# A change to a kernel

A Trainium2 kernel in raw Bass. Each change is traced through the code before it is run; then its result is given, and at the end why.

## The inputs

The reference program's inputs, by name, type and shape:

~~~text
x: float32 [2048, 256]
adj: float32 [2048, 2048]
L0_gnn_W_sa: float32 [256, 256]
L0_gnn_a_sa: float32 [1, 512]
L0_gnn_W_gcnb: float32 [256, 256]
L0_gnn_b_gcnb: float32 [256]
L0_gnn_Wa: float32 [1, 512]
L0_gnn_ba: float32 [1]
L0_gnn_Wb: float32 [1, 512]
L0_gnn_bb: float32 [1]
L0_ffn_ln1_g: float32 [256]
L0_ffn_ln1_b: float32 [256]
L0_ffn_ln2_g: float32 [256]
L0_ffn_ln2_b: float32 [256]
L0_ffn_wq: float32 [256, 256]
L0_ffn_bq: float32 [256]
L0_ffn_wk: float32 [256, 256]
L0_ffn_bk: float32 [256]
L0_ffn_wv: float32 [256, 256]
L0_ffn_bv: float32 [256]
L0_ffn_wo: float32 [256, 256]
L0_ffn_bo: float32 [256]
L0_ffn_router_w: float32 [256, 8]
L0_ffn_router_b: float32 [8]
L0_ffn_w1: float32 [8, 256, 1024]
L0_ffn_b1: float32 [8, 1024]
L0_ffn_w2: float32 [8, 1024, 256]
L0_ffn_b2: float32 [8, 256]
~~~

## The kernel

This version passes the check below. Parts that the changes do not touch are left out, as marked.

~~~python
from contextlib import ExitStack
import concourse.bass as bass
from concourse import mybir
ALU = mybir.AluOpType
ACT = mybir.ActivationFunctionType
AX = mybir.AxisListType
F32 = mybir.dt.float32
F16 = mybir.dt.float16
U32 = mybir.dt.uint32
P = 128
N, D = 2048, 256
T, KT = N // P, D // P
HEADS, DK = 8, 32
FF, EXPERTS, TOPK = 1024, 8, 2
FT = FF // P
CAP = -(-N * 16 // (10 * EXPERTS))
SLOTS = EXPERTS * CAP
WSCALE = 64.0
ESCALE = 1024.0
SKIP = 2 * 4096
EPS = 1e-5
LEAK = 0.01
SCALE = 1.0 / float(DK) ** 0.5
QC = 512
PAIR = 2
BANK = 512
HROWS = 3 * DK
def gnn_moe_kernel(nc: bass.Bass, x, adj, W_sa, a_sa, W_gcnb, b_gcnb, Wa, ba, Wb, bb,
                   ln1_g, ln1_b, ln2_g, ln2_b, wq, bq, wk, bk, wv, bv, wo, bo,
                   router_w, router_b, w1, b1, w2, b2, out):
    with ExitStack() as ctx:
        def sb(name, shape, dt=F32):
            return ctx.enter_context(nc.sbuf_tensor(name, shape, dt))
        def sem(name):
            return ctx.enter_context(nc.semaphore(name))
        moe_in = nc.dram_tensor("moe_in", (SLOTS + 1, D), F32, kind="Internal").ap()
        moe_x = nc.dram_tensor("moe_x", (SLOTS + 1, D + 1), F32, kind="Internal").ap()
        XI = sb("XI", [P, T, D + 2])
        X, token = XI[:, :, 0:D], XI[:, :, D:D + 1].bitcast(U32)
        Z = sb("Z", [P, T, D])
        T3 = sb("T3", [P, KT * N])
        R1 = sb("R1", [P, 16384])
        R2 = sb("R2", [P, 12736])
        xT = T3[:, :].rearrange("p (k n) -> p k n", k=KT)
        zT = T3[:, :].bitcast(F16).rearrange("p (s k n) -> p s k n", s=2, k=KT)
        adj_rows = R1[:, :].rearrange("p (b i n) -> p b i n", b=4, i=PAIR)
        stacks = R1[:, :].bitcast(F16).rearrange("p (s h n) -> p s h n", s=2, h=HEADS)
        q_stack, k_stack = stacks[:, 0], stacks[:, 1]
        NB = R1[:, 0:T * D].rearrange("p (t d) -> p t d", t=T)
        w_land = [R1[:, 8192 + b * 4096:8192 + (b + 1) * 4096] for b in range(2)]
        w_split = [R1[:, o:o + 4096].bitcast(F16).rearrange("p (s n) -> p s n", s=2) for o in (4096, 0)]
        w1_of = [w[:, :, 0:2048].rearrange("p s (k f) -> p s k f", k=KT) for w in w_split]
        w2_of = [w[:, :, 2048:4096].rearrange("p s (f d) -> p s f d", f=FT) for w in w_split]
        HW = D + 2
        GW = D + 2
        H = R2[:, 0:T * HW].bitcast(F16).rearrange("p (s t d) -> p s t d", s=2, t=T)
        o = T * HW
        G = R2[:, o:o + T * GW].bitcast(F16).rearrange("p (s t d) -> p s t d", s=2, t=T)
# ... lines 59 to 63 left out
        xb = R2[:, o:o + PAIR * GW].rearrange("p (i d) -> p i d", i=PAIR)
        assert o + PAIR * GW <= 12736
        V = R2[:, 0:T * D].rearrange("p (t d) -> p t d", t=T)
        PTK = 4
        PT = R2[:, 4096:4096 + PTK * 4 * QC].rearrange("p (s n) -> p s n", s=PTK)
        parts = [R2[:, o:o + 2048].bitcast(F16).rearrange("p (s n) -> p s n", s=2) for o in (4096, 6144, 8192, 10240)]
        N2 = R1[:, 0:T * D].rearrange("p (t d) -> p t d", t=T)
        HIDN = FT * CAP
# ... lines 72 to 81 left out
        WA, WB = D + 2, D + 4
        WG = sb("WG", [P, KT, WA + WB])
        wqkvo = sb("wqkvo", [P, 4, KT, D])
        rw = sb("rw", [P, KT, EXPERTS])
        rows = sb("rows", [P, 5, D])
        rb_bc = sb("rb_bc", [P, EXPERTS])
        gate_b = sb("gate_b", [P, 2])
        cols = sb("cols", [P, 6, KT])
# ... lines 90 to 108 left out
        W = scratch[:, 0:2048].rearrange("p (b n) -> p b n", b=4)
        E16 = scratch[:, 2048:3584].bitcast(F16).rearrange("p (b s n) -> p b s n", b=3, s=2)
        Ab = scratch[:, 3584:4352].bitcast(F16).rearrange("p (b n) -> p b n", b=3)
        gv = scratch[:, 4352:5888].rearrange("p (i s n) -> p i s n", i=PAIR, s=3)
# ... lines 113 to 125 left out
        def piece(at, words):
            return small[:, at * P:at * P + words]
# ... lines 128 to 142 left out
        wide = [ctx.enter_context(nc.psum_tensor(f"wide{i}", [P, 2 * BANK], F32)) for i in range(2)]
        B = [wide[i // 2][:, i % 2 * BANK:(i % 2 + 1) * BANK] for i in range(4)]
        B += [ctx.enter_context(nc.psum_tensor(f"B{i}", [P, BANK], F32))[:, :] for i in range(4, 8)]
        x_in = [sem(f"x_in{i}") for i in range(4)]
        adj_in = [sem(f"adj_in{i}") for i in range(4)]
        gnn_w_in, block_w_in, bias_in, experts_b_in = sem("gnn_w_in"), sem("block_w_in"), sem("bias_in"), sem("experts_b_in")
# ... lines 149 to 156 left out
        turned = sem("turned")
        turned_kept = sem("turned_kept")
        z_lo = sem("z_lo")
# ... lines 160 to 167 left out
        adjT_done = sem("adjT_done")
# ... lines 169 to 174 left out
        e_lo = sem("e_lo")
        neg_sr_made = sem("neg_sr_made")
        gnn_mm = sem("gnn_mm")
        gate_v = sem("gate_v")
        gate_e = sem("gate_e")
        gnn_v = sem("gnn_v")
        gnn_e = sem("gnn_e")
        gnn_read_act = sem("gnn_read_act")
        gnn_read_dve = sem("gnn_read_dve")
        gnn_half = sem("gnn_half")
        x1_made = sem("x1_made")
        qk_done = sem("qk_done")
        qk_hi = sem("qk_hi")
        qk_lo = sem("qk_lo")
        qk_kept = sem("qk_kept")
        qk_lo2 = sem("qk_lo2")
        v_copied = sem("v_copied")
        stacked = [sem(f"stacked{i}") for i in range(5)]
        v_done = sem("v_done")
# ... lines 194 to 244 left out
        CH = T // PAIR
        JP = T // 2
        UNITS = (HEADS // 4) * (N // QC)
        POOL_KT = (0, 1, 2, 3, 4, 6, 8, 9, 12, 13)
        PE_KT = (5, 7, 10, 11, 14, 15)
        POOL_OPS = len(POOL_KT) - 1
        STEPS = 4 * T
        PAIRS = 32
        RING = [("scores", i) for i in range(PAIRS)]
        for h in range(4):
            RING.insert(min(8 * (h + 1) + 2 + h, PAIRS + h), ("row", h))
        RING_STEPS = (1, 1, 4, 6, 7, 8, 9, 13, 13, 17, 18, 21, 22, 25, 25, 29, 29, 32, 34, 36, 36, 38, 39, 40,
                      42, 45, 45, 48, 49, 51, 51, 53, 53, 57, 57, 62)
        assert len(RING_STEPS) == len(RING)
        def ring_at(n):
            return [k for k in range(len(RING)) if RING_STEPS[k] == n]
        def ring_readers(u, k):
            if k < 2:
                u, k = u - 1, k + len(RING)
            if u < 0:
                return None
            kind, i = RING[k - 2]
            return (kind, PAIRS * u + i + 1) if kind == "scores" else (kind, 4 * u + i + 1)
        QK_JOBS = [(0, 0, 0)] + [(1, 0, c) for c in range(4)] + [(0, 0, c) for c in range(1, 4)]
        QK_JOBS += [(1, 1, c) for c in range(4)] + [(0, 1, c) for c in range(4)]
        STACKS = ((0, 0, 0, 1, 1), (1, 0, 0, 4, 5), (0, 0, 1, 4, 8), (1, 1, 0, 4, 12), (0, 1, 0, 4, 16))
        def part_of(s, g):
            return parts[2 * g + 1 - s]
        V_EARLY = T // 2
        SIDE_JOBS = [("v", t) for t in range(V_EARLY, T)] + [("qk", m) for m in range(8, 16)]
        def side_jobs(k):
            return [SIDE_JOBS[k // 2]] if k % 2 == 0 and k // 2 < len(SIDE_JOBS) else []
        TC = QC // P
        CHUNKS = N // QC
        def stage_of(n, first):
            c = (n - first) // 14
            return c if n >= first and (n - first) % 14 == 0 and c < CHUNKS - 1 else None
        WO_STEP, STATS_STEP, NORM_STEP, TURN_STEP, ROUTER_STEP, TOP_STEP, POS_STEP, SLOT_STEP = 2, 6, 10, 22, 25, 28, 31, 34
# ... lines 283 to 285 left out
        def column(v):
            return v.rearrange("(k p) -> p k", p=P)
# ... lines 288 to 291 left out
                def load_x(i):
                    sp.dma_start(X[:, 4 * i:4 * i + 4, :], xv[:, 4 * i:4 * i + 4, :]).then_inc(x_in[i], 16)
# ... lines 294 to 348 left out
                def load_w(e):
                    sp.dma_start(w_land[e % 2][:, 0:2048].rearrange("p (k f) -> p k f", k=KT),
                                 w1[e].rearrange("(k p) f -> p k f", p=P)).then_inc(w_in[e % 2], 16)
                    sp.dma_start(w_land[e % 2][:, 2048:4096].rearrange("p (f d) -> p f d", f=FT),
                                 w2[e].rearrange("(f p) d -> p f d", p=P)).then_inc(w_in[e % 2], 16)
                def load_xe(e):
                    r = 1 + e * CAP
                    sp.dma_start(xrow[e % 2][:, 0:full, :],
                                 moe_in[r:r + full * P].rearrange("(t p) d -> p t d", p=P)).then_inc(xe_in[e % 2], 16)
                    sp.dma_start(xrow[e % 2][0:rest, full, :], moe_in[r + full * P:r + CAP]).then_inc(xe_in[e % 2], 16)
                def load_xslot(e):
                    if e >= 2:
                        sp.wait_ge(y_out[e % 2], 16 * 4 * (e // 2))
                    r = 1 + e * CAP
                    sp.dma_start(xslot[e % 2][:, 0:full, :],
                                 moe_x[r:r + full * P].rearrange("(t p) d -> p t d", p=P)).then_inc(xs_in[e % 2], 16)
                    sp.dma_start(xslot[e % 2][0:rest, full, :], moe_x[r + full * P:r + CAP]).then_inc(xs_in[e % 2], 16)
# ... lines 366 to 394 left out
        def _(pool):
            nc.gpsimd.memset(identf[:, :], 0.0).then_inc(pool_step, 1)
            nc.gpsimd.memset(tri16[:, :], 1.0).then_inc(pool_step, 1)
            nc.gpsimd.memset(zeros[:, :], 0.0).then_inc(const_made, 1)
            nc.gpsimd.memset(ones16[:, :], 1.0).then_inc(const_made, 1)
            nc.gpsimd.memset(onesf[:, :], 1.0).then_inc(const_made, 1)
            nc.gpsimd.memset(half[:, :], -0.5).then_inc(const_made, 1)
            nc.gpsimd.iota(eid[:, :], [[1, EXPERTS]], base=0, channel_multiplier=0,
                           allow_small_or_imprecise_dtypes=True).then_inc(const_made, 1)
            nc.gpsimd.iota(eoff[:, :], [[CAP, EXPERTS]], base=0, channel_multiplier=0,
                           allow_small_or_imprecise_dtypes=True).then_inc(const_made, 1)
            nc.gpsimd.iota(token, [[P, T], [0, 1]], base=0, channel_multiplier=1).then_inc(const_made, 1)
            nc.gpsimd.iota(blank[:, D:D + 1].bitcast(U32), [[0, 1]], base=SKIP, channel_multiplier=0).then_inc(const_made, 1)
            pool.wait_ge(pool_step, 2)
            nc.gpsimd.affine_select(out=identf[:, :], in_=identf[:, :], compare_op=ALU.not_equal, fill=1.0,
                                    base=0, pattern=[[-1, P]], channel_multiplier=1).then_inc(pool_step, 1)
            nc.gpsimd.affine_select(out=tri16[:, :], in_=tri16[:, :], compare_op=ALU.is_ge, fill=0.0,
                                    base=0, pattern=[[1, P]], channel_multiplier=-1).then_inc(const_made, 1)
            pool.wait_ge(pool_step, 3)
            nc.gpsimd.tensor_copy(ident16[:, :], identf[:, :]).then_inc(const_made, 1)
            pool.wait_ge(const_made, 10)
            n_var = [0]
            def inv_std(t0, t1):
                n_var[0] += 1
                pool.wait_ge(var_made, n_var[0])
                nc.gpsimd.tensor_tensor(rstd[:, t0:t1], veps[:, t0:t1], half[:, t0:t1], ALU.pow).then_inc(rstd_made, 1)
            for i in range(4):
                inv_std(4 * i, 4 * i + 4)
            def add_s(n):
                c, jp = n // JP, n % JP
                if n >= 4:
                    pool.wait_ge(e_lo, n - 3)
                nc.gpsimd.tensor_tensor(
                    W[:, n % 4, :].rearrange("p (j i) -> p j i", j=2),
                    neg_sl[:, c * PAIR * P:(c + 1) * PAIR * P].unsqueeze(1).to_broadcast((P, 2, PAIR * P)),
                    neg_sr[:, 2 * jp:2 * jp + 2].unsqueeze(2).to_broadcast((P, 2, PAIR * P)), ALU.add).then_inc(s_made, 1)
            def add_gnn(c):
                t0 = c * PAIR
                pool.wait_ge(gnn_e, c + 1)
                nc.gpsimd.tensor_scalar(gv[:, :, 2, :], gv[:, :, 2, :], 0.5, 0.5, ALU.mult, ALU.add).then_inc(gnn_half, 1)
                pool.wait_ge(gnn_half, c + 1)
                nc.gpsimd.tensor_tensor(X[:, t0:t0 + PAIR, :], X[:, t0:t0 + PAIR, :], gv[:, :, 2, :], ALU.add).then_inc(x1_made, 1)
            pool.wait_ge(neg_sr_made, 1)
            pool.wait_ge(sl_kept, 4)
            for n in range(CH * JP):
                add_s(n)
                if n % JP == 5 and n > JP:
                    add_gnn(n // JP - 1)
                if n % JP == 6 and n > JP:
                    inv_std((n // JP - 1) * PAIR, n // JP * PAIR)
                if n % JP == 1 and n > 2 * JP:
                    inv_std((n // JP - 2) * PAIR, (n // JP - 1) * PAIR)
            inv_std((CH - 2) * PAIR, (CH - 1) * PAIR)
            add_gnn(CH - 1)
            inv_std(T - PAIR, T)
            inv_std(T - PAIR, T)
            def add_bv(t):
                pool.wait_ge(v_copied, t + 1)
                nc.gpsimd.tensor_tensor(V[:, t, :], V[:, t, :], rows[:, 1, :], ALU.add).then_inc(v_kept, 1)
            pool.wait_ge(bias_in, 192)
            for t in range(V_EARLY):
                add_bv(t)
            for kind, m in SIDE_JOBS:
                if kind == "v":
                    add_bv(m)
                else:
                    s, g, c = QK_JOBS[m]
                    pool.wait_ge(qk_kept, m - 7)
                    cs = slice(c * QC, (c + 1) * QC)
                    nc.gpsimd.tensor_tensor(part_of(s, g)[:, 1, cs], qk32[:, m % 2, :], part_of(s, g)[:, 0, cs],
                                            ALU.subtract).then_inc(qk_lo2, 1)
            for u in range(UNITS - 1):
                for i in range(1, len(POOL_KT)):
                    kt = POOL_KT[i]
                    first = i == 1
                    if first and u > 0:
                        pool.wait_ge(den_done, u)
                    else:
                        pool.wait_ge(pool_summed, u * POOL_OPS + i - 1)
                    pool.wait_ge(p_made, STEPS * u + 4 * kt + 4)
                    nc.gpsimd.tensor_tensor(pool_sum, PT[:, POOL_KT[0] % PTK, :] if first else pool_sum,
                                            PT[:, kt % PTK, :], ALU.add).then_inc(pool_summed, 1)
            def finish_h2(c):
                inv_std(c * TC, (c + 1) * TC)
                if c == CHUNKS - 1:
                    return
                pool.wait_ge(normed, (c + 1) * TC)
                for t in range(c * TC, (c + 1) * TC):
                    nc.gpsimd.tensor_tensor(X[:, t, :], X[:, t, :], Z[:, t, :], ALU.add).then_inc(x12_pool, 1)
                pool.wait_ge(x12_pool, (c + 1) * TC)
                for t in range(c * TC, (c + 1) * TC):
                    nc.gpsimd.tensor_tensor(Z[:, t, :], N2[:, t, :], rows[:, 3, :], ALU.mult).then_inc(pool_step, 1)
                pool.wait_ge(pool_step, 3 + (c + 1) * TC)
                for t in range(c * TC, (c + 1) * TC):
                    nc.gpsimd.tensor_tensor(Z[:, t, :], Z[:, t, :], rows[:, 4, :], ALU.add).then_inc(h2_pool, 1)
            def scatter(c):
                pool.wait_ge(slots_made, c + 1)
                if c < CHUNKS - 1:
                    pool.wait_ge(h2_pool, (c + 1) * TC)
                else:
                    pool.wait_ge(h2_dve, TC)
                for t in range(c * TC, (c + 1) * TC):
                    pool.indirect_dma_start(moe_in[:, :], bass.IndirectOffsetOnAxis(ap=slot_s[:, t:t + 1], axis=0),
                                            Z[:, t, :], None, bounds_check=SLOTS, oob_is_err=False).then_inc(scattered[c], 16)
# ... lines 499 to 518 left out
        def _(pe):
# ... lines 520 to 522 left out
            def turn_rows(src, ready0, c):
                pe.wait_ge(rows_ready, ready0 + 4 * (c + 1))
                for k in range(KT):
                    i = turn_n[0]
                    if i >= 2:
                        pe.wait_ge(turned_kept, i - 1)
                        pe.wait_ge(z_lo, min(i - 1, 8))
                    for j in range(4):
                        ins = nc.tensor.transpose(B[i % 2][:, j * P:(j + 1) * P],
                                                  src[:, 4 * c + j, k * P:(k + 1) * P], identf[:, :])
                    ins.then_inc(turned, 1)
                    turn_n[0] += 1
            PARTS = ((0, 0), (0, 1), (1, 0))
            def project(t):
                pe.wait_ge(turned_kept, 2 * (t // 4 + 1))
                pe.wait_ge(z_lo, 2 * (t // 4 + 1))
                if t >= 2:
                    pe.wait_ge(proj_act, 2 * (t - 1))
                    pe.wait_ge(proj_dve, t - 1)
                for lo, hi, b in ((0, WA, 2 + t % 2), (WA, WA + WB, 4 + t % 2)):
                    for n, (a, q) in enumerate(PARTS):
                        for k in range(KT):
                            ins = mm(B[b][:, 0:hi - lo], zT[:, a, k, t * P:(t + 1) * P], WG16[:, q, k, lo:hi],
                                     start=(n == 0 and k == 0), stop=(n == 2 and k == KT - 1))
                ins.then_inc(proj_done, 1)
# ... lines 548 to 564 left out
            def turn_adj(c, jp):
                n = c * JP + jp
                if jp == 0:
                    pe.wait_ge(adj_in[c % 4], 16 * (c // 4 + 1))
                if n >= 4:
                    pe.wait_ge(adjT_kept, n - 3)
                    pe.wait_ge(e_masked, n - 3)
                for j in range(2):
                    for i in range(PAIR):
                        ins = nc.tensor.transpose(B[n % 4][:, (j * PAIR + i) * P:(j * PAIR + i + 1) * P],
                                                  adj_rows[:, c % 4, i, (2 * jp + j) * P:(2 * jp + j + 1) * P], identf[:, :])
                ins.then_inc(adjT_done, 1)
            pe.wait_ge(proj_dve, T)
            pe.wait_ge(proj_act, 2 * T)
# ... lines 579 to 581 left out
            for c in range(CH):
                for jp in range(JP):
# ... lines 584 to 586 left out
                    if jp == 0 and c > 0:
                        pe.wait_ge(gnn_read_act, c * PAIR)
                        pe.wait_ge(gnn_read_dve, c * PAIR)
                    pe.wait_ge(adjT_kept, n + 1)
                    pe.wait_ge(e_hi, n + 1)
                    pe.wait_ge(e_lo, n + 1)
                    for j in range(2):
                        jt = 2 * jp + j
                        for i in range(PAIR):
                            a = (j * PAIR + i) * P
                            mm(B[6 + i][:, 0:GW], Ab[:, n % 3, a:a + P], G[:, 0, jt, :], start=(jt == 0), stop=False)
                            mm(B[6 + i][:, 0:GW], Ab[:, n % 3, a:a + P], G[:, 1, jt, :], start=False, stop=(jt == T - 1))
                            for k, (r, q) in enumerate(((0, 0), (0, 1), (1, 0))):
                                ins = mm(B[4 + i][:, 0:D + 1], E16[:, n % 3, r, a:a + P], H[:, q, jt, 0:D + 1],
                                         start=(jt == 0 and k == 0), stop=(jt == T - 1 and k == 2))
                    ins.then_inc(gnn_mm, 1)
            for c in range(4):
                turn_rows(NB, T, c)
            pe.wait_ge(block_w_in, 80)
            pe.wait_ge(gnn_read_act, CH * PAIR)
            pe.wait_ge(gnn_read_dve, CH * PAIR)
            def make_qk(m):
                s, g, c = QK_JOBS[m]
                if m < 8:
                    pe.wait_ge(turned_kept, 8 + 2 * (c + 1))
                if m >= 2:
                    pe.wait_ge(qk_hi, m - 1)
                    if m < 10:
                        pe.wait_ge(qk_lo, m - 1)
                    else:
                        pe.wait_ge(qk_kept, m - 9)
                for k in range(KT):
                    ins = mm(B[4 + m % 2], wqkvo[:, s, k, g * P:(g + 1) * P], xT[:, k, c * QC:(c + 1) * QC],
                             start=(k == 0), stop=(k == KT - 1))
                ins.then_inc(qk_done, 1)
            def make_v(t):
                if t >= 2:
                    pe.wait_ge(v_copied, t - 1)
                for k in range(KT):
                    ins = mm(B[6 + t % 2][:, 0:D], xT[:, k, t * P:(t + 1) * P], wqkvo[:, 2, k, :],
                             start=(k == 0), stop=(k == KT - 1))
                ins.then_inc(v_done, 1)
            for m in range(8):
                make_qk(m)
            for t in range(V_EARLY):
                make_v(t)
            NC = N // QC
            def make_max(u, k):
                g, c = u // NC, u % NC
                kind, i = RING[k]
                reader = ring_readers(u, k)
                if reader is not None:
                    pe.wait_ge(max_read if reader[0] == "scores" else max_placed, reader[1])
                if kind == "scores":
                    h, qt, part = i // 8, i // 2 % 4, i % 2
# ... lines 642 to 653 left out
            def scores(u, n):
                g, c = u // NC, u % NC
                kt, h = n // 4, n % 4
                m = STEPS * u + n
                if m >= 2:
                    pe.wait_ge(p_made, m - 1)
                mm(B[4 + m % 2], k_stack[0:HROWS + 1, 4 * g + h, kt * P:(kt + 1) * P],
                   q_stack[0:HROWS + 1, 4 * g + h, c * QC:(c + 1) * QC], start=True, stop=True).then_inc(s_mm, 1)
            def sum_rows(src, first, last):
                for h in range(4):
                    ins = mm(B[7][h * DK:(h + 1) * DK, :], onesf[:, :], src[:, h * QC:(h + 1) * QC], start=first, stop=last)
                return ins
# ... lines 666 to 678 left out
            def sum_p(u):
                if u == UNITS - 1:
                    pe.wait_ge(dve_summed, POOL_OPS)
                else:
                    pe.wait_ge(pool_summed, (u + 1) * POOL_OPS)
                sum_rows(pool_sum, False, True).then_inc(den_done, 1)
            def make_wo(t):
                pe.wait_ge(ctx_kept, UNITS - CHUNKS + t // TC + 1)
                if t >= 2:
                    pe.wait_ge(x2_made, t - 1)
                for k in range(KT):
                    ins = mm(B[t % 2][:, 0:D], xT[:, k, t * P:(t + 1) * P], wqkvo[:, 3, k, :],
                             start=(k == 0), stop=(k == KT - 1))
                ins.then_inc(wo_done, 1)
            def turn_h2(c):
                pe.wait_ge(normed, (c + 1) * TC)
                if c > 0:
                    pe.wait_ge(lg_read, c)
                    pe.wait_ge(pos_read, 2 * c)
                for k in range(KT):
                    for j in range(TC):
                        ins = nc.tensor.transpose(B[2 + k][:, j * P:(j + 1) * P],
                                                  N2[:, c * TC + j, k * P:(k + 1) * P], identf[:, :])
                    ins.then_inc(turned, 1)
            def make_logits(c):
                pe.wait_ge(turned_kept, 16 + KT * (c + 1))
                for j in range(TC):
                    t = c * TC + j
                    for k in range(KT):
                        ins = mm(B[2][:, j * EXPERTS:(j + 1) * EXPERTS], xT[:, k, t * P:(t + 1) * P], rw[:, k, :],
                                 start=(k == 0), stop=(k == KT - 1))
                ins.then_inc(lg_done, 1)
            def make_pos(c):
                pe.wait_ge(sel_made, c + 1)
                ts = slice(c * TC, (c + 1) * TC)
                mm(B[3][:, 0:TC * EXPERTS], tri16[:, :], sel16[:, ts, :].rearrange("p t e -> p (t e)"), start=True, stop=False)
                mm(B[3][:, 0:TC * EXPERTS], ones16[:, :], pre16[:, ts, :].rearrange("p t e -> p (t e)"),
                   start=False, stop=True).then_inc(pos_done, 1)
            def make_end(c):
                for j in range(TC):
                    make_wo(c * TC + j)
                turn_h2(c)
                make_logits(c)
                make_pos(c)
# ... lines 723 to 762 left out
            def turn_xe(e):
                pe.wait_ge(xe_in[e % 2], 32 * (e // 2 + 1))
                for k in range(KT):
                    if e > 0:
                        pe.wait_ge(xe_lo, 2 * (e - 1) + k + 1)
                    for i, r in enumerate(tile_rows):
                        ins = nc.tensor.transpose(B[k][:, i * P:i * P + r], xrow[e % 2][0:r, i, k * P:(k + 1) * P],
                                                  identf[0:r, 0:r])
                    ins.then_inc(xe_turned, 1)
            def turn_y(e, i):
                pe.wait_ge(f2_kept, 2 * (e + 1))
                m, r = 4 * e + i, tile_rows[i]
                if m >= 2:
                    pe.wait_ge(y_kept, m - 1)
                for d in range(KT):
                    ins = nc.tensor.transpose(B[6 + m % 2][0:r, d * P:(d + 1) * P], yT[:, d, i * P:i * P + r], identf[:, :])
                ins.then_inc(y_turned, 1)
# ... lines 780 to 811 left out
        def _(act):
            act_n = [0]
            def link(ins):
                act_n[0] += 1
                ins.then_inc(act_step, 1)
                act.wait_ge(act_step, act_n[0])
            A = nc.scalar.activation
            def high_z(c):
                for i in range(2 * c, 2 * c + 2):
                    act.wait_ge(turned, i + 1)
                    A(zT[:, 0, i % 2, c * BANK:(c + 1) * BANK], B[i % 2][:, :], ACT.Copy).then_inc(turned_kept, 1)
            def keep_projection(t):
                act.wait_ge(proj_done, t + 1)
                A(H[:, 0, t, 0:D], B[2 + t % 2][:, 0:D], ACT.Copy, scale=1.0 / WSCALE).then_inc(proj_act, 1)
                A(G[:, 0, t, :], B[4 + t % 2][:, 0:GW], ACT.Copy, scale=1.0 / WSCALE).then_inc(proj_act, 1)
# ... lines 827 to 829 left out
            A(WG16[:, 0], WG[:, :, :], ACT.Copy, scale=WSCALE).then_inc(wg_hi, 1)
            A(wsl16[:, 0], wsl_bc, ACT.Copy, scale=WSCALE).then_inc(wg_hi, 1)
            for t in range(T):
                keep_projection(t)
                if t in (3, 7):
                    high_z(t // 4 + 2)
            for c in range(4):
                act.wait_ge(sl_done, c + 1)
                A(neg_sl[:, c * BANK:(c + 1) * BANK], B[6 + c % 2][:, :], ACT.Copy, scale=-1.0 / WSCALE).then_inc(sl_kept, 1)
            def read_sums(c):
                act.wait_ge(gnn_mm, (c + 1) * JP)
                if c > 0:
                    act.wait_ge(gnn_v, c)
                for i in range(PAIR):
                    A(xa[:, i, 0:D + 1], B[4 + i][:, 0:D + 1], ACT.Copy).then_inc(gnn_read_act, 1)
            def tanh_gates(c):
                act.wait_ge(gate_v, c + 1)
                A(gt[:, :, 2:4], gt[:, :, 0:2], ACT.Tanh, scale=0.5).then_inc(gate_e, 1)
            def tanh_gnn(c):
                act.wait_ge(gnn_v, c + 1)
                A(gv[:, :, 2, :], gv[:, :, 1, :], ACT.Tanh, scale=0.5).then_inc(gnn_e, 1)
            def exp_e(n):
                act.wait_ge(logit_made, n + 1)
                A(W[:, n % 4, :], W[:, n % 4, :], ACT.Exp).then_inc(e_made, 1)
            def keep_adj(n):
                act.wait_ge(adjT_done, n + 1)
                if n >= 3:
                    act.wait_ge(gnn_mm, n - 2)
                A(Ab[:, n % 3, :], B[n % 4][:, :], ACT.Copy).then_inc(adjT_kept, 1)
            def high_e(n):
                act.wait_ge(e_masked, n + 1)
                if n >= 3:
                    act.wait_ge(gnn_mm, n - 2)
                A(E16[:, n % 3, 0, :], W[:, n % 4, :], ACT.Copy, scale=ESCALE).then_inc(e_hi, 1)
            for n in range(-2, CH * JP):
                if n > 0 and n % JP == 0:
                    read_sums(n // JP - 1)
                if n + 2 < CH * JP:
                    keep_adj(n + 2)
                if 0 <= n + 1 < CH * JP:
                    high_e(n + 1)
                if n + 2 < CH * JP:
                    exp_e(n + 2)
                if n > 0 and n % JP == 0:
                    tanh_gates(n // JP - 1)
                if n > JP and n % JP == 1:
                    tanh_gnn(n // JP - 1)
            read_sums(CH - 1)
            tanh_gates(CH - 1)
            tanh_gnn(CH - 1)
            act.wait_ge(bias_in, 192)
            for i in range(8):
                c, k = i // KT, i % KT
                act.wait_ge(turned, 8 + i + 1)
                A(xT[:, k, c * BANK:(c + 1) * BANK], B[i % 2][:, :], ACT.Identity, bias=cols[:, 1, k:k + 1],
                  scale=cols[:, 0, k:k + 1]).then_inc(turned_kept, 1)
            def keep_qk(m):
                s, g, c = QK_JOBS[m]
                cs = slice(c * QC, (c + 1) * QC)
                bias = cols[:, 2 + s, g:g + 1]
                act.wait_ge(qk_done, m + 1)
                A(part_of(s, g)[:, 0, cs], B[4 + m % 2][:, :], ACT.Identity, bias=bias).then_inc(qk_hi, 1)
                if m >= 8:
                    if m >= 10:
                        act.wait_ge(qk_lo2, m - 9)
                    A(qk32[:, m % 2, :], B[4 + m % 2][:, :], ACT.Identity, bias=bias).then_inc(qk_kept, 1)
            def copy_v(t):
                act.wait_ge(v_done, t + 1)
                A(V[:, t, :], B[6 + t % 2][:, 0:D], ACT.Copy).then_inc(v_copied, 1)
            for m in range(8):
                keep_qk(m)
            for t in range(V_EARLY):
                copy_v(t)
            def place_max(u, h):
                g, c = u // NC, u % NC
                act.wait_ge(max_turned, 4 * u + h + 1)
                A(q_stack[HROWS:HROWS + 1, 4 * g + h, c * QC:(c + 1) * QC],
                  wide[RING.index(("row", h)) % 2][0:1, 0:QC], ACT.Copy).then_inc(max_placed, 1)
            NC = N // QC
            for k in range(len(RING)):
# ... lines 910 to 918 left out
            def keep_h2(c):
                for k in range(KT):
                    act.wait_ge(turned, 16 + KT * c + k + 1)
                    A(xT[:, k, c * QC:(c + 1) * QC], B[2 + k][:, :], ACT.Identity, bias=cols[:, 5, k:k + 1],
                      scale=cols[:, 4, k:k + 1]).then_inc(turned_kept, 1)
            row_steps = {}
            for h in range(4):
                k = RING.index(("row", h))
                row_steps[min(RING_STEPS[k] + 2, STEPS - 1)] = h
            for m in range(UNITS * STEPS):
# ... lines 929 to 936 left out
                if h == 0 and m >= 4 * PTK:
# ... lines 938 to 940 left out
                    if kt0 in POOL_KT and u0 == UNITS - 1:
                        act.wait_ge(dve_summed, max(POOL_KT.index(kt0), 1))
                    elif kt0 in POOL_KT:
                        act.wait_ge(pool_summed, u0 * POOL_OPS + max(POOL_KT.index(kt0), 1))
                A(PT[:, kt % PTK, h * QC:(h + 1) * QC], B[4 + m % 2], ACT.Exp, scale=SCALE).then_inc(p_made, 1)
            keep_h2(CHUNKS - 1)
            def weight_hi(e, q):
                part = slice(q * 1024, (q + 1) * 1024)
                if q == 0:
                    act.wait_ge(w_in[e % 2], 32 * (e // 2 + 1))
                    if e >= 2:
                        act.wait_ge(f2_done, KT * (e - 1))
                A(w_split[e % 2][:, 0, part], w_land[e % 2][:, part], ACT.Copy, scale=WSCALE).then_inc(w_hi, 1)
            def x_hi(e):
                for k in range(KT):
                    act.wait_ge(xe_turned, 2 * e + k + 1)
                    A(xeT[e % 2][:, 0, k, :], B[k][:, 0:CAP], ACT.Copy).then_inc(xe_hi, 1)
# ... lines 958 to 977 left out
        def _(dve):
            v = nc.vector
            n_step = [0]
            def step(ins):
                n_step[0] += 1
                ins.then_inc(dve_step, 1)
            def settle():
                dve.wait_ge(dve_step, n_step[0])
            def link(ins):
                step(ins)
                settle()
            norms = [0]
            def norm_stats(src, t0=0, t1=T, wait=None):
                for t in range(t0, t1):
                    if wait is not None:
                        wait(t)
                    step(v.bn_stats(stats[:, t, :], src[:, t, :]))
                settle()
                for t in range(t0, t1):
                    step(v.bn_aggr(mv[:, t, :], stats[:, t, :]))
                settle()
                v.tensor_scalar(veps[:, t0:t1], mv[:, t0:t1, 1], EPS, None, ALU.add).then_inc(var_made, 1)
                norms[0] += 1
            def await_rstd():
                dve.wait_ge(rstd_made, norms[0])
            def normalise(dst, src, t):
                return v.tensor_scalar(dst[:, t, :], src[:, t, :], mv[:, t, 0:1], rstd[:, t:t + 1], ALU.subtract, ALU.mult)
            def stats_x(c):
                norm_stats(X, 4 * c, 4 * c + 4, wait=lambda t: dve.wait_ge(x_in[c], 16))
            def norm_x(c):
                dve.wait_ge(rstd_made, c + 1)
                for t in range(4 * c, 4 * c + 4):
                    normalise(Z, X, t).then_inc(rows_ready, 1)
            def low_z(c):
                for i in range(2 * c, 2 * c + 2):
                    dve.wait_ge(turned_kept, i + 1)
                    part = zT[:, :, i % 2, c * BANK:(c + 1) * BANK]
                    v.tensor_tensor(part[:, 1], B[i % 2][:, :], part[:, 0], ALU.subtract).then_inc(z_lo, 1)
# ... lines 1016 to 1033 left out
            v.scalar_tensor_tensor(out=wsl16[:, 1], in0=wsl_bc, scalar=WSCALE, in1=wsl16[:, 0],
                                   op0=ALU.mult, op1=ALU.subtract).then_inc(wg_lo, 1)
            stats_x(2)
            stats_x(3)
# ... lines 1038 to 1041 left out
            for t in range(T):
# ... lines 1043 to 1048 left out
                v.scalar_tensor_tensor(out=G[:, 1, t, :], in0=B[4 + t % 2][:, 0:GW], scalar=1.0 / WSCALE,
                                       in1=G[:, 0, t, :], op0=ALU.mult, op1=ALU.subtract).then_inc(proj_dve, 1)
                if t in (3, 7):
                    low_z(t // 4 + 2)
            settle()
            v.tensor_scalar(neg_sr[:, :], sc[:, :, 1], -1.0, None, ALU.mult).then_inc(neg_sr_made, 1)
            dve.wait_ge(bias_in, 192)
            def logits(n):
                dve.wait_ge(s_made, n + 1)
                v.scalar_tensor_tensor(out=W[:, n % 4, :], in0=W[:, n % 4, :], scalar=LEAK, in1=W[:, n % 4, :],
                                       op0=ALU.mult, op1=ALU.min).then_inc(logit_made, 1)
            def mask(n):
                dve.wait_ge(e_made, n + 1)
                dve.wait_ge(adjT_kept, n + 1)
                v.tensor_tensor(W[:, n % 4, :], B[n % 4][:, :], W[:, n % 4, :], ALU.mult).then_inc(e_masked, 1)
            def low_e(n):
                dve.wait_ge(e_hi, n + 1)
                if n >= 3:
                    dve.wait_ge(gnn_mm, n - 2)
                v.scalar_tensor_tensor(out=E16[:, n % 3, 1, :], in0=W[:, n % 4, :], scalar=ESCALE, in1=E16[:, n % 3, 0, :],
                                       op0=ALU.mult, op1=ALU.subtract).then_inc(e_lo, 1)
            def read_sums(c):
                dve.wait_ge(gnn_mm, (c + 1) * JP)
                for i in range(PAIR):
                    v.tensor_copy(xb[:, i, :], B[6 + i][:, 0:GW]).then_inc(gnn_read_dve, 1)
            def gate(c):
                t0 = c * PAIR
                dve.wait_ge(gnn_read_dve, (c + 1) * PAIR)
                v.tensor_tensor(gt[:, :, 0:2], xb[:, :, D:GW], u2[:, t0:t0 + PAIR, :], ALU.add).then_inc(gate_v, 1)
                for i in range(PAIR):
                    step(v.tensor_tensor(gv[:, i, 0, :], xb[:, i, 0:D], rows[:, 0, :], ALU.add))
                dve.wait_ge(gnn_read_act, (c + 1) * PAIR)
                link(v.tensor_scalar(gt[:, :, 4:5], xa[:, :, D:D + 1], ESCALE * 1e-5, None, ALU.add))
                step(v.reciprocal(gt[:, :, 5:6], gt[:, :, 4:5]))
                dve.wait_ge(gate_e, c + 1)
                link(v.tensor_scalar(gt[:, :, 6:8], gt[:, :, 2:4], 0.5, 0.5, ALU.mult, ALU.add))
                step(v.tensor_tensor(gt[:, :, 5:6], gt[:, :, 5:6], gt[:, :, 6:7], ALU.mult))
                for i in range(PAIR):
                    step(v.tensor_scalar(gv[:, i, 0, :], gv[:, i, 0, :], gt[:, i, 7:8], None, ALU.mult))
                settle()
                for i in range(PAIR):
                    step(v.scalar_tensor_tensor(out=gv[:, i, 1, :], in0=xa[:, i, 0:D], scalar=gt[:, i, 5:6],
                                                in1=gv[:, i, 0, :], op0=ALU.mult, op1=ALU.add))
                settle()
                v.memset(junk[:, 4:5], 0.0).then_inc(gnn_v, 1)
            def x1_stats(c):
                dve.wait_ge(x1_made, c + 1)
                norm_stats(X, c * PAIR, (c + 1) * PAIR)
            def norm_x1(c):
                dve.wait_ge(rstd_made, 4 + 2 * c + 1)
                for t in range(c * PAIR, (c + 1) * PAIR):
                    step(normalise(Z, X, t))
                settle()
                norm_stats(Z, c * PAIR, (c + 1) * PAIR)
            def norm_z1(c0, c1):
                dve.wait_ge(rstd_made, 4 + 2 * c1)
                for t in range(c0 * PAIR, c1 * PAIR):
                    normalise(NB, Z, t).then_inc(rows_ready, 1)
            EARLY = CH - 2
            for n in range(-2, CH * JP):
                if n >= 0:
                    low_e(n)
                if n > 0 and n % JP == 0:
                    read_sums(n // JP - 1)
                if 0 <= n + 1 < CH * JP:
                    mask(n + 1)
                if n + 2 < CH * JP:
                    logits(n + 2)
                if n > 0 and n % JP == 0:
                    gate(n // JP - 1)
                if n > JP and n % JP == 3:
                    x1_stats(n // JP - 1)
                if n > JP and n % JP == 6:
                    norm_x1(n // JP - 1)
                if n == (CH - 1) * JP + 5:
                    dve.wait_ge(adjT_done, 5 * JP)
                    norm_z1(0, EARLY)
            read_sums(CH - 1)
            gate(CH - 1)
            norm_z1(EARLY, CH - 1)
            x1_stats(CH - 1)
            norm_x1(CH - 1)
            norm_z1(CH - 1, CH)
            for m in range(8):
                s, g, c = QK_JOBS[m]
                cs = slice(c * QC, (c + 1) * QC)
                dve.wait_ge(qk_hi, m + 1)
                v.scalar_tensor_tensor(out=part_of(s, g)[:, 1, cs], in0=B[4 + m % 2][:, :], scalar=cols[:, 2 + s, g:g + 1],
                                       in1=part_of(s, g)[:, 0, cs], op0=ALU.add, op1=ALU.subtract).then_inc(qk_lo, 1)
            NC = N // QC
            DIVIDE_STEPS = (9, 16, 17, 24, 26)
            def read_max(u, k):
                kind, i = RING[k]
                if kind == "row":
                    return
                m = PAIRS * u + i
                dve.wait_ge(max_mm, m + 1)
                v.tensor_reduce(mx[:, i // 2, i % 2, :], wide[k % 2][:, :].rearrange("p (a n) -> p a n", a=2),
                                AX.X, ALU.max).then_inc(max_read, 1)
                if i % 8 == 7:
                    h = i // 8
                    hs = slice(4 * h, 4 * h + 4)
                    dve.wait_ge(max_read, m + 1)
                    link(v.tensor_reduce(nm[:, hs], mx[:, hs, :, :].rearrange("p n a b -> p n (a b)"), AX.X, ALU.max))
                    if u > 0:
                        dve.wait_ge(max_turned, 4 * (u - 1) + h + 1)
                    v.tensor_scalar(nm16[:, hs], nm[:, hs], -1.0, None, ALU.mult).then_inc(negmax, 1)
            def save_ctx(u):
                g, c = u // NC, u % NC
                dve.wait_ge(pv_done, T * (u + 1))
                v.tensor_copy(xT[:, g, c * QC:(c + 1) * QC], B[6]).then_inc(ctx_saved, 1)
            def invert_sums(u, q):
                dve.wait_ge(den_done, u + 1)
                if u > 0 and q == 0:
                    dve.wait_ge(ctx_kept, u)
                part = slice(q * P, (q + 1) * P)
                v.reciprocal(rden[:, part], B[7][:, part]).then_inc(sums_inverted, 1)
            def divide_ctx(u):
                g, c = u // NC, u % NC
                dve.wait_ge(sums_inverted, 4 * (u + 1))
                dve.wait_ge(ctx_saved, u + 1)
                part = xT[:, g, c * QC:(c + 1) * QC]
                v.tensor_tensor(part, part, rden, ALU.mult).then_inc(ctx_kept, 1)
            def sum_probs(i):
                if i == 1:
                    dve.wait_ge(den_done, UNITS - 1)
                else:
                    dve.wait_ge(dve_summed, i - 1)
                dve.wait_ge(p_made, STEPS * (UNITS - 1) + 4 * POOL_KT[i] + 4)
                v.tensor_tensor(pool_sum, PT[:, POOL_KT[0] % PTK, :] if i == 1 else pool_sum,
                                PT[:, POOL_KT[i] % PTK, :], ALU.add).then_inc(dve_summed, 1)
            def sum_x2(c):
                tiles = range(c * TC, (c + 1) * TC)
                for t in tiles:
                    dve.wait_ge(wo_done, t + 1)
                    v.tensor_tensor(Z[:, t, :], B[t % 2][:, 0:D], Z[:, t, :], ALU.add).then_inc(x2_made, 1)
                dve.wait_ge(x2_made, (c + 1) * TC)
                norm_stats(Z, c * TC, (c + 1) * TC)
            def norm_x2(c):
                await_rstd()
                for t in range(c * TC, (c + 1) * TC):
                    normalise(N2, Z, t).then_inc(normed, 1)
            def finish_h2(c):
                tiles = range(c * TC, (c + 1) * TC)
                for t in tiles:
                    v.tensor_tensor(X[:, t, :], X[:, t, :], Z[:, t, :], ALU.add).then_inc(x12_dve, 1)
                dve.wait_ge(normed, (c + 1) * TC)
                dve.wait_ge(x12_dve, TC)
                for t in tiles:
                    step(v.tensor_tensor(Z[:, t, :], N2[:, t, :], rows[:, 3, :], ALU.mult))
                settle()
                for t in tiles:
                    v.tensor_tensor(Z[:, t, :], Z[:, t, :], rows[:, 4, :], ALU.add).then_inc(h2_dve, 1)
# ... lines 1202 to 1274 left out
            def weight_lo(e, q):
                part = slice(q * 1024, (q + 1) * 1024)
                dve.wait_ge(w_hi, 4 * e + q + 1)
                v.scalar_tensor_tensor(out=w_split[e % 2][:, 1, part], in0=w_land[e % 2][:, part], scalar=WSCALE,
                                       in1=w_split[e % 2][:, 0, part], op0=ALU.mult, op1=ALU.subtract).then_inc(w_lo, 1)
            def x_lo(e):
                for k in range(KT):
                    dve.wait_ge(xe_hi, 2 * e + k + 1)
                    v.tensor_tensor(xeT[e % 2][:, 1, k, :], B[k][:, 0:CAP], xeT[e % 2][:, 0, k, :],
                                    ALU.subtract).then_inc(xe_lo, 1)
            def keep_y(e, i):
                r = tile_rows[i]
                dve.wait_ge(y_turned, 4 * e + i + 1)
                if i == 0:
                    dve.wait_ge(xs_in[e % 2], 32 * (e // 2 + 1))
                    if e >= 2:
                        dve.wait_ge(y_out[e % 2], 16 * 4 * (e // 2))
                v.tensor_tensor(yrow[e % 2][0:r, i, :], B[6 + (4 * e + i) % 2][0:r, 0:D], xslot[e % 2][0:r, i, 0:D],
                                ALU.add).then_inc(y_kept, 1)
# ... lines 1294 to 1316 left out
_INS = ['x', 'adj', 'L0_gnn_W_sa', 'L0_gnn_a_sa', 'L0_gnn_W_gcnb', 'L0_gnn_b_gcnb', 'L0_gnn_Wa', 'L0_gnn_ba',
# ... lines 1318 to 1320 left out
def kernel(**inputs):
# ... lines 1322 to 1327 left out
    for name in _INS:
        a = _np.ascontiguousarray(inputs[name])
        arrays[f"in_{name}_dram"] = a
        args.append(nc.dram_tensor(f"in_{name}_dram", a.shape, _mybir.dt.from_np(a.dtype), kind="ExternalInput").ap())
    args.append(nc.dram_tensor("out_dram", (N, D), _mybir.dt.from_np(_np.dtype("float32")), kind="ExternalOutput").ap())
# ... lines 1333 to 1336 left out
~~~

## The check

Each version is built for the chip and then run in the instruction-level simulator with its race detector on. The run must end, and the outputs must be finite and agree with the reference within bounds. A version can fail by a data race, a semaphore race, a deadlock, NaN or inf, wrong values, a read of memory that it has not written, or a refusal by the build. The simulator fills memory that was never written with NaN and refuses most reads of bytes that still belong to an earlier tile.

## Change 1, to the kernel above

~~~diff
--- before.py
+++ after.py
@@ -46,7 +46,7 @@
         adj_rows = R1[:, :].rearrange("p (b i n) -> p b i n", b=4, i=PAIR)
         stacks = R1[:, :].bitcast(F16).rearrange("p (s h n) -> p s h n", s=2, h=HEADS)
         q_stack, k_stack = stacks[:, 0], stacks[:, 1]
-        NB = R1[:, 0:T * D].rearrange("p (t d) -> p t d", t=T)
+        NB = R1[:, T * D:2 * T * D].rearrange("p (t d) -> p t d", t=T)
         w_land = [R1[:, 8192 + b * 4096:8192 + (b + 1) * 4096] for b in range(2)]
         w_split = [R1[:, o:o + 4096].bitcast(F16).rearrange("p (s n) -> p s n", s=2) for o in (4096, 0)]
         w1_of = [w[:, :, 0:2048].rearrange("p s (k f) -> p s k f", k=KT) for w in w_split]
@@ -181,6 +181,7 @@
         gnn_e = sem("gnn_e")
         gnn_read_act = sem("gnn_read_act")
         gnn_read_dve = sem("gnn_read_dve")
+        xb_made = sem("xb_made")
         gnn_half = sem("gnn_half")
         x1_made = sem("x1_made")
         qk_done = sem("qk_done")
@@ -428,6 +429,10 @@
                     W[:, n % 4, :].rearrange("p (j i) -> p j i", j=2),
                     neg_sl[:, c * PAIR * P:(c + 1) * PAIR * P].unsqueeze(1).to_broadcast((P, 2, PAIR * P)),
                     neg_sr[:, 2 * jp:2 * jp + 2].unsqueeze(2).to_broadcast((P, 2, PAIR * P)), ALU.add).then_inc(s_made, 1)
+            def add_bias(c):
+                pool.wait_ge(gnn_read_dve, (c + 1) * PAIR)
+                nc.gpsimd.tensor_tensor(gv[:, :, 0, :], xb[:, :, 0:D],
+                                        rows[:, 0, :].unsqueeze(1).to_broadcast((P, PAIR, D)), ALU.add).then_inc(xb_made, 1)
             def add_gnn(c):
                 t0 = c * PAIR
                 pool.wait_ge(gnn_e, c + 1)
@@ -435,16 +440,19 @@
                 pool.wait_ge(gnn_half, c + 1)
                 nc.gpsimd.tensor_tensor(X[:, t0:t0 + PAIR, :], X[:, t0:t0 + PAIR, :], gv[:, :, 2, :], ALU.add).then_inc(x1_made, 1)
             pool.wait_ge(neg_sr_made, 1)
+            pool.wait_ge(bias_in, 192)
             pool.wait_ge(sl_kept, 4)
             for n in range(CH * JP):
                 add_s(n)
-                if n % JP == 5 and n > JP:
+                if n % JP == 4 and n > JP:
+                    add_bias(n // JP - 1)
+                if n % JP == 7 and n > JP:
                     add_gnn(n // JP - 1)
-                if n % JP == 6 and n > JP:
-                    inv_std((n // JP - 1) * PAIR, n // JP * PAIR)
-                if n % JP == 1 and n > 2 * JP:
+                if n % JP in (0, 3) and n >= 2 * JP:
                     inv_std((n // JP - 2) * PAIR, (n // JP - 1) * PAIR)
-            inv_std((CH - 2) * PAIR, (CH - 1) * PAIR)
+            for _ in range(2):
+                inv_std((CH - 2) * PAIR, (CH - 1) * PAIR)
+            add_bias(CH - 1)
             add_gnn(CH - 1)
             inv_std(T - PAIR, T)
             inv_std(T - PAIR, T)
@@ -600,7 +608,7 @@
                                 ins = mm(B[4 + i][:, 0:D + 1], E16[:, n % 3, r, a:a + P], H[:, q, jt, 0:D + 1],
                                          start=(jt == 0 and k == 0), stop=(jt == T - 1 and k == 2))
                     ins.then_inc(gnn_mm, 1)
-            for c in range(4):
+            for c in range(3):
                 turn_rows(NB, T, c)
             pe.wait_ge(block_w_in, 80)
             pe.wait_ge(gnn_read_act, CH * PAIR)
@@ -627,6 +635,8 @@
                              start=(k == 0), stop=(k == KT - 1))
                 ins.then_inc(v_done, 1)
             for m in range(8):
+                if m == 3:
+                    turn_rows(NB, T, 3)
                 make_qk(m)
             for t in range(V_EARLY):
                 make_v(t)
@@ -872,17 +882,19 @@
                     exp_e(n + 2)
                 if n > 0 and n % JP == 0:
                     tanh_gates(n // JP - 1)
-                if n > JP and n % JP == 1:
+                if n > JP and n % JP == 2:
                     tanh_gnn(n // JP - 1)
             read_sums(CH - 1)
             tanh_gates(CH - 1)
             tanh_gnn(CH - 1)
             act.wait_ge(bias_in, 192)
-            for i in range(8):
-                c, k = i // KT, i % KT
-                act.wait_ge(turned, 8 + i + 1)
-                A(xT[:, k, c * BANK:(c + 1) * BANK], B[i % 2][:, :], ACT.Identity, bias=cols[:, 1, k:k + 1],
-                  scale=cols[:, 0, k:k + 1]).then_inc(turned_kept, 1)
+            def keep_h(c):
+                for k in range(KT):
+                    act.wait_ge(turned, 8 + 2 * c + k + 1)
+                    A(xT[:, k, c * BANK:(c + 1) * BANK], B[k][:, :], ACT.Identity, bias=cols[:, 1, k:k + 1],
+                      scale=cols[:, 0, k:k + 1]).then_inc(turned_kept, 1)
+            for c in range(3):
+                keep_h(c)
             def keep_qk(m):
                 s, g, c = QK_JOBS[m]
                 cs = slice(c * QC, (c + 1) * QC)
@@ -897,6 +909,8 @@
                 act.wait_ge(v_done, t + 1)
                 A(V[:, t, :], B[6 + t % 2][:, 0:D], ACT.Copy).then_inc(v_copied, 1)
             for m in range(8):
+                if m == 3:
+                    keep_h(3)
                 keep_qk(m)
             for t in range(V_EARLY):
                 copy_v(t)
@@ -1075,12 +1089,12 @@
                 t0 = c * PAIR
                 dve.wait_ge(gnn_read_dve, (c + 1) * PAIR)
                 v.tensor_tensor(gt[:, :, 0:2], xb[:, :, D:GW], u2[:, t0:t0 + PAIR, :], ALU.add).then_inc(gate_v, 1)
-                for i in range(PAIR):
-                    step(v.tensor_tensor(gv[:, i, 0, :], xb[:, i, 0:D], rows[:, 0, :], ALU.add))
                 dve.wait_ge(gnn_read_act, (c + 1) * PAIR)
                 link(v.tensor_scalar(gt[:, :, 4:5], xa[:, :, D:D + 1], ESCALE * 1e-5, None, ALU.add))
                 step(v.reciprocal(gt[:, :, 5:6], gt[:, :, 4:5]))
+            def apply_gate(c):
                 dve.wait_ge(gate_e, c + 1)
+                dve.wait_ge(xb_made, c + 1)
                 link(v.tensor_scalar(gt[:, :, 6:8], gt[:, :, 2:4], 0.5, 0.5, ALU.mult, ALU.add))
                 step(v.tensor_tensor(gt[:, :, 5:6], gt[:, :, 5:6], gt[:, :, 6:7], ALU.mult))
                 for i in range(PAIR):
@@ -1098,12 +1112,20 @@
                 dve.wait_ge(rstd_made, 4 + 2 * c + 1)
                 for t in range(c * PAIR, (c + 1) * PAIR):
                     step(normalise(Z, X, t))
+            def z1_stats(c):
                 settle()
                 norm_stats(Z, c * PAIR, (c + 1) * PAIR)
             def norm_z1(c0, c1):
                 dve.wait_ge(rstd_made, 4 + 2 * c1)
+                dve.wait_ge(adjT_done, 6 * JP)
                 for t in range(c0 * PAIR, c1 * PAIR):
                     normalise(NB, Z, t).then_inc(rows_ready, 1)
+            def low_qk(m):
+                s, g, c = QK_JOBS[m]
+                cs = slice(c * QC, (c + 1) * QC)
+                dve.wait_ge(qk_hi, m + 1)
+                v.scalar_tensor_tensor(out=part_of(s, g)[:, 1, cs], in0=B[4 + m % 2][:, :], scalar=cols[:, 2 + s, g:g + 1],
+                                       in1=part_of(s, g)[:, 0, cs], op0=ALU.add, op1=ALU.subtract).then_inc(qk_lo, 1)
             EARLY = CH - 2
             for n in range(-2, CH * JP):
                 if n >= 0:
@@ -1116,25 +1138,29 @@
                     logits(n + 2)
                 if n > 0 and n % JP == 0:
                     gate(n // JP - 1)
-                if n > JP and n % JP == 3:
+                if n > JP and n % JP == 2:
+                    apply_gate(n // JP - 1)
+                if n > JP and n % JP == 5:
                     x1_stats(n // JP - 1)
                 if n > JP and n % JP == 6:
                     norm_x1(n // JP - 1)
-                if n == (CH - 1) * JP + 5:
-                    dve.wait_ge(adjT_done, 5 * JP)
-                    norm_z1(0, EARLY)
+                if n > JP and n % JP == 7:
+                    z1_stats(n // JP - 1)
+                c = (1, 3, 4, 5, 6, 7).index(n % JP) if n % JP in (1, 3, 4, 5, 6, 7) else EARLY
+                if n > (CH - 1) * JP and c < EARLY:
+                    norm_z1(c, c + 1)
             read_sums(CH - 1)
             gate(CH - 1)
             norm_z1(EARLY, CH - 1)
+            apply_gate(CH - 1)
             x1_stats(CH - 1)
+            low_qk(0)
             norm_x1(CH - 1)
+            z1_stats(CH - 1)
+            low_qk(1)
             norm_z1(CH - 1, CH)
-            for m in range(8):
-                s, g, c = QK_JOBS[m]
-                cs = slice(c * QC, (c + 1) * QC)
-                dve.wait_ge(qk_hi, m + 1)
-                v.scalar_tensor_tensor(out=part_of(s, g)[:, 1, cs], in0=B[4 + m % 2][:, :], scalar=cols[:, 2 + s, g:g + 1],
-                                       in1=part_of(s, g)[:, 0, cs], op0=ALU.add, op1=ALU.subtract).then_inc(qk_lo, 1)
+            for m in range(2, 8):
+                low_qk(m)
             NC = N // QC
             DIVIDE_STEPS = (9, 16, 17, 24, 26)
             def read_max(u, k):
~~~

### Trace

1. The hunks, in order.
- NB moves from R1 words 0..4095 to 4096..8191.
- Semaphore `xb_made` is new.
- Pool gains `add_bias` (reads xb and rows, writes gv slot 0) and a `bias_in` wait. `add_gnn` moves to n%8==7, `inv_std` to 0 and 3, and the tail is rewritten.
- PE runs `turn_rows(NB, T, 3)` after `make_qk(2)`.
- ACT runs `tanh_gnn` at n%8==2, and `keep_h(3)` after `keep_qk(2)`.
- DVE loses the bias add, and `gate` is split into `gate` and `apply_gate`.
- `z1_stats` is split off `norm_x1`. `norm_z1` waits `adjT_done` 48 and runs one pair at a time. `low_qk(0)` and `low_qk(1)` move among the last chunk's work.

2. NB's bytes. CH=8, JP=8. `adj_rows` buffers are 4096 words, so NB is now buffer 1, used by chunks 1 and 5. `dve.wait_ge(adjT_done, 6 * JP)` is 48, and turn 47 is the last of chunk 5. Each turn's increment sits on its last transpose, and the Trainium skill (TensorE) states that matmuls complete in program order, so buffer 1 is free. No chunk above 5 maps to it, since 6 and 7 take buffers 2 and 3.

3. Could a stack DMA overwrite NB while tiles 12..15 are still unread? `q_stack` is words 0..8191, 1024 per head. By its tuple, the first STACKS entry is q, group 0, after one job: heads 0..3, words 0..4095, now disjoint from NB. Only q of group 1 covers 4096..8191, and its tuple names 16 jobs. PE issues job 3 and later after `turn_rows` 3, and job 4 waits `turned_kept` 16. The SP lines that issue the stacks are left out; their tables agree with this.

4. `norm_z1` coverage. n=57,59,60,61,62,63 give c=0..5; n=58 gives 6, which is skipped. The tail adds pairs 6 and 7. `rows_ready` goes 16 → 28 after pair 5, → 30, → 32. `turn_rows` c=2 needs 28, c=3 needs 32.

5. Count of `inv_std`. Four at the start. n=16,19,24,27,...,56,59 give two each for chunks 0..5, which is 12. The tail gives two for chunk 6 and two for chunk 7. The total is 20. DVE's `var_made` order is x1(c), z1(c), at n%8 of 5 and 7: 5,6 for chunk 0, and 17,18 for chunk 6. At Pool n=16 the range is (0,2) and `var_made` 5 is x1(0); at n=19 value 6 is z1(0). Tile ranges match the counts.

6. Does a middle trip lock? Chunk 0:
- Pool n=12 needs `e_lo` 9, then `gnn_read_dve` 2, both from DVE n=8. DVE n=10 issues `logits(12)`, then `apply_gate(0)` waits `gate_e` 1 (ACT n=8) and `xb_made` 1. That is met.
- ACT n=10 waits `gnn_v` 1 after `exp_e(12)`, whose logits DVE made before `apply_gate`.
- Pool n=15 needs `e_lo` 12 (DVE n=11), then `gnn_e` 1. DVE n=13 waits `x1_made` 1.
- Pool n=16 needs `e_lo` 13 (DVE n=12) and `var_made` 5 (DVE n=13). DVE n=14 waits `rstd_made` 5.
- Pool n=19 needs `e_lo` 16 and `var_made` 6, both by the end of DVE n=15.

No wait looks forward. Later chunks repeat this shifted by 8; Pool n=20 for chunk 1 needs `e_lo` 17 (DVE n=16), before `apply_gate(1)` at DVE n=18.

7. The last chunk. DVE n=61 waits `x1_made` 7; Pool n=63 needs `e_lo` 60, done at n=59. DVE n=62 waits 17, the first tail `inv_std`. DVE n=63 gives `var_made` 18. Then `read_sums(7)` gives `gnn_read_dve` 16, which `add_bias(7)` awaits. `gate(7)`, `norm_z1(6,7)` at `rstd_made` 18 and `apply_gate(7)` at `xb_made` 8 follow, then `gnn_v` 8, `gnn_e` 8, `x1_made` 8. No cycle.

8. `low_qk(0)` before tile 14 and 15 are normalised: can PE reach job 0? It needs `rows_ready` 28, `gnn_read_act` 16, `gnn_read_dve` 16 and `turned_kept` 10, all independent of `low_qk`. ACT has passed `tanh_gnn(7)`, since `x1_made` 8 required it. Job 1 has no read wait. Job 2 needs `turned_kept` 12, `qk_hi` 1 and `qk_lo` 1. `turn_rows` 3 then waits `rows_ready` 32 from DVE, which needs only `low_qk(1)` before it, hence job 1. ACT's `keep_qk(2)` needs job 2, already ahead of the turn. That closes.

9. Banks in the delayed turn. i=14,15 use B[0],B[1] and wait `turned_kept` 13 and 14, given by `keep_h(2)`. `keep_h(3)` waits `turned` 15 and 16 and reads B[k], with i%2==k. Job 3 (chunk 2) needs 14, job 4 (chunk 3) needs 16, so later users of wide[0] on PE follow ACT's read. `make_max` is partly left out but follows on PE. Jobs use B[4], B[5], which were read before `gnn_read_act` 16.

10. `add_bias` operands: [P,2,256] for `gv[:, :, 0, :]`, `xb[:, :, 0:D]` and the broadcast row, all fp32 SBUF, legal for GpSimd. rows is covered by `pool.wait_ge(bias_in, 192)`. DVE takes that same wait before its first logit, so no cycle arises through the loads.

11. Cross-engine hazards on gv and xb.
- gv slot 0: the old reader is the `scalar_tensor_tensor` of chunk c-1, settled before `gnn_v`. Pool passed `gnn_e` c in `add_gnn(c-1)` before `add_bias(c)`, so it is ordered.
- xb: `read_sums(c+1)` on DVE follows `dve.wait_ge(xb_made, c + 1)` in `apply_gate(c)`.
- gv slots 1 and 2: `apply_gate(c+1)` follows `x1_stats(c)`, which waited `x1_made` c+1, hence after ACT's and Pool's reads.

12. Other state held across the gate split. xa is rewritten by ACT only after `gnn_v` c. gt column 5 comes from the reciprocal, a `step`; the `link` in `apply_gate` settles it before the multiply. gt 0:2 is overwritten only after `gate_e`. For Z, `z1_stats` begins with `settle()`, so `norm_x1`'s writes have landed and its mv reads are over.

13. Early `keep_qk` writes: parts[1] and parts[0] span R2 4096..8191. H and G end at word 8256 and are dead after `gnn_mm` 64, while xb lies above 8256; parts of group 1 wait for jobs 8 and later. `apply_gate(7)` is therefore untouched. xa and u2 are placed in lines left out; even if either sat lower, `keep_qk` on ACT follows `tanh_gnn(7)`, after their last reads.

14. Weighing. No fault was found. The riskiest access is Pool's read of xb and write of gv slot 0, closed by `gnn_read_dve`, the `gnn_e` chain and `dve.wait_ge(xb_made, c + 1)`. The next is NB's late read beside the q stack, closed by NB's move. What remains is the unseen SP stack lines. The forecast is that the version passes.

Verdict before the run: it passes the check (chance of passing: 88 in 100).

### Result

The version passed the check.

## Why change 1 passed

A near version failed with a data race:

~~~text
RaceCondition: Single-core race (core 0)
WRITE(R1) without proper synchronization with prior op READ(R1) which is PE instruction #1815, but this WRITE is only synchronized with PE instructions through #1810. The current op is SDMA packets on HWDGE queue of SP (qSPDynamicHW) engines 0,1,2,3,4,5,6,7,8,9,10,11,12,13,14,15 (#72 on engine 0).
Prior Instruction I-3302 :  PE Matmult wait:S[z_lo]>=8 out=[dt.float32@wide0_set:[[1024, 128], [1, 128]]] in=[dt.float32@identf_set:[[128, 128], [1, 128]], dt.float32@R1_set+3072:[[16384, 128], [1, 128]]] start_tensor_calc=True stop_tensor_calc=True is_transpose=True tile_size=(128, 128) tile_position=(0, 0) 
[cut]
~~~

From that version to this one:

~~~diff
--- before.py
+++ after.py
@@ -47,5 +47,5 @@
         stacks = R1[:, :].bitcast(F16).rearrange("p (s h n) -> p s h n", s=2, h=HEADS)
         q_stack, k_stack = stacks[:, 0], stacks[:, 1]
-        NB = R1[:, 0:T * D].rearrange("p (t d) -> p t d", t=T)
+        NB = R1[:, T * D:2 * T * D].rearrange("p (t d) -> p t d", t=T)
         w_land = [R1[:, 8192 + b * 4096:8192 + (b + 1) * 4096] for b in range(2)]
         w_split = [R1[:, o:o + 4096].bitcast(F16).rearrange("p (s n) -> p s n", s=2) for o in (4096, 0)]
@@ -1118,5 +1118,5 @@
             def norm_z1(c0, c1):
                 dve.wait_ge(rstd_made, 4 + 2 * c1)
-                dve.wait_ge(adjT_done, 5 * JP)
+                dve.wait_ge(adjT_done, 6 * JP)
                 for t in range(c0 * PAIR, c1 * PAIR):
                     normalise(NB, Z, t).then_inc(rows_ready, 1)
~~~

The easiest place to break was the delayed `turn_rows(NB, T, 3)`: PE now reads NB tiles 12 to 15 after `make_qk(2)`, while the q stack is already being filled. `stacks` gives each head 1024 words of R1, so q heads 0..3 take words 0..4095 and heads 4..7 take 4096..8191. The STACKS entry `(0, 0, 0, 1, 1)` suggests the first group 0 write needs one job only; the SP lines are left out.

The near version kept NB at words 0..4095. Its message names a PE transpose reading `R1_set+3072`, which is tile 12 (12 × 256), and an SP DMA writing R1 that is ordered only after PE #1810. The read is #1815. The gap of five fits two matmuls each for jobs 1 and 2, then this transpose, so the DMA likely followed job 0. Before the change, all four turns preceded `make_qk(0)`, which protected the same reads.

`NB = R1[:, T * D:2 * T * D]` removes that overlap. By its tuple, only q of group 1 reaches those words, after 16 jobs. The move puts NB on adjacency buffer 1, last used by chunk 5, hence `adjT_done, 6 * JP` (48). A wait of 40 with the moved NB was not run. The rule, that a write must be ordered after an earlier read of the same bytes, comes from the message.

On a chip. No chip run of this version is shown, and a pass in the simulator leaves that open.

The trace in hindsight. The forecast was right. Step 3 decided it: it asked whether a stack DMA could overwrite NB before tiles 12..15 were turned, and found q of group 0 at words 0..4095, disjoint from the moved NB. Step 2 gave the matching adjacency count of 48. Step 3 rested on the STACKS tuple because the SP lines are left out; the near message supports that reading, and the pass settles that doubt for the simulator. Step 13's "xb lies above 8256" and its allowance for xa and u2 rested on left-out lines, and step 9 on a partly printed `make_max`. Step 14 ranked the xb access above NB, but named NB next.

To carry over. When a read of a shared buffer is moved later past the jobs that release a DMA, compute which words each DMA then writes. If the buffer is moved to avoid them, recount the wait for the new words' previous readers.
